# A change to a kernel

A Trainium2 kernel in Tile for eight cores. Each change is traced through the code before it is run; then its result is given, and at the end why.

## The inputs

From the reference program:

~~~python
kernel_name = 'mk_adj_resnorm_d2_adj_r2_dfb6c8'
~~~

The reference program's inputs, by name, type and shape, before any split over the cores:

~~~text
x: bfloat16 [128, 64, 384]
adj: bfloat16 [128, 64, 64]
L0_gnn_wq: bfloat16 [384, 384]
L0_gnn_bq: bfloat16 [384]
L0_gnn_wk: bfloat16 [384, 384]
L0_gnn_bk: bfloat16 [384]
L0_gnn_wv: bfloat16 [384, 384]
L0_gnn_bv: bfloat16 [384]
L0_gnn_wo: bfloat16 [384, 384]
L0_gnn_bo: bfloat16 [384]
L0_gnn_w1: bfloat16 [384, 1536]
L0_gnn_b1: bfloat16 [1536]
L0_gnn_w2: bfloat16 [1536, 384]
L0_gnn_b2: bfloat16 [384]
L0_gnn_alpha1: bfloat16 [384]
L0_gnn_gamma1: bfloat16 [384]
L0_gnn_alpha2: bfloat16 [384]
L0_gnn_gamma2: bfloat16 [384]
L1_gnn_Wl: bfloat16 [2, 384, 384]
L1_gnn_bl: bfloat16 [2, 384]
L1_gnn_Ws: bfloat16 [2, 384, 384]
L1_gnn_bs: bfloat16 [2, 384]
L1_gnn_Wr: bfloat16 [2, 384, 384]
L1_gnn_br: bfloat16 [2, 384]
L1_gnn_ln_w: bfloat16 [2, 384]
L1_gnn_ln_b: bfloat16 [2, 384]
~~~

## The kernel

This version passes the check below.

~~~python
import concourse.tile as tile
import concourse.bass as bass
from concourse import mybir
from concourse.kernels.custom_comms.mesh import tile_mesh_allgather_device
BF = mybir.dt.bfloat16
F32 = mybir.dt.float32
ACTF = mybir.ActivationFunctionType
ALU = mybir.AluOpType
AX = mybir.AxisListType
D = 384
NP = 4
SHARD = ("core_a", "core_b", "hbm")
def input_shard_spec():
    return {"x": (SHARD, None, None), "adj": (SHARD, None, None)}
SCHED = """
q0*10 a0 a1 q1*4 a0 q1*2 a0 q1*2 a0 q1*2 a1 a2 a1 w*2 a1 a0 w*2 m
a2 a3 a2 a1 w*2 a2 w*2 f0*3 a2 f0*2 a3 f0*2 a3 f0*2 a3 f0*3 y0 a3 y0 y1 f1*4 y0 y1 f1*4 y1 f1*4
w*10 g00 y2 g01 g00*2 y2 g00 y3 g01*2 g00 y2 g01 g00 y3 g02 g01 y3
g10 g02*2 g01 g03 g02 g10*2 g11 g02 g10 g03*2 g02 g10 g11*2 g03 g11 g12 g03 g10 g11 g03 g12*2 g13 g11 g12 g13*2 g12 g13 g12 g13 g13
g00 g01 g02 g03 g10 g11 g12 g13 m
"""
def bc(ap, axis, n):
    a = ap.unsqueeze(axis)
    shape = list(a.shape)
    shape[axis] = n
    return a.to_broadcast(shape)
def kernel(tc: tile.TileContext, ins: dict, outs: list) -> None:
    nc = tc.nc
    out = outs[0].rearrange("b n d -> (b n) d")
    x = ins["x"].rearrange("b n d -> (b n) d")
    adj = ins["adj"]
    V, S, G, T = nc.vector, nc.scalar, nc.gpsimd, nc.tensor
    SC_ATT = 48 ** -0.5
    SC_GNN = 384 ** -0.5
    group = [list(range(8))]
    with tc.sbuf_pool(name="cst", bufs=1) as cst, tc.sbuf_pool(name="act", bufs=1) as act, tc.sbuf_pool(
        name="wk", bufs=2
    ) as wk, tc.psum_pool(name="ps", bufs=1) as ps:
        TAGS = {"m": 3, "s": 2, "t": 1, "o": 2}
        def P1(shape, dt, nm, tag="m"):
            return ps.tile(shape, dt, tag=tag, bufs=TAGS[tag], name=nm)
        NOSYNC = mybir.DependencyInfo(mybir.DependencyClass.NoSync, mybir.DependencyReason.DATA)
        x_sb = act.tile([128, 8, D], BF, name="x_sb")
        xr = x.rearrange("(t p) d -> p t d", p=128)
        nc.sync.dma_start(out=x_sb[:, 0:2, :], in_=xr[:, 0:2, :])
        nc.sync.dma_start(out=x_sb[:, 2:4, :], in_=xr[:, 2:4, :])
        def wload(nm, src, eng, kt=3, raw=False):
            if raw:
                t = wk.tile([128, kt, src.shape[1]], BF, name=nm, tag="raw", bufs=6)
            else:
                t = cst.tile([128, kt, src.shape[1]], BF, name=nm)
            eng.dma_start(out=t[:], in_=src.rearrange("(k p) d -> p k d", p=128))
            return t
        rows = cst.tile([32, 128], BF, name="rows")
        V.memset(rows[:], 0.0)
        wq_d = wload("wq_d", ins["L0_gnn_wq"], nc.scalar, raw=True)
        wk_d = wload("wk_d", ins["L0_gnn_wk"], nc.scalar, raw=True)
        for k, nm in enumerate(("L0_gnn_bq", "L0_gnn_bk", "L0_gnn_bv")):
            nc.scalar.dma_start(
                out=rows[4 * k:4 * k + 4].rearrange("p (h c) -> p h c", h=2)[:, :, 0:48],
                in_=ins[nm].rearrange("(p h c) -> p h c", h=2, c=48),
            )
        for nm, r0, n in (("L0_gnn_b1", 12, 12), ("L0_gnn_alpha1", 24, 3), ("L0_gnn_gamma1", 27, 3)):
            nc.scalar.dma_start(out=rows[r0:r0 + n], in_=ins[nm].rearrange("(r c) -> r c", c=128))
        adjA = cst.tile([128, NP, 2, 64], BF, name="adjA")
        adjr = adj.rearrange("(q s) i j -> s i q j", s=2)
        for s in range(2):
            nc.sync.dma_start(out=adjA[s * 64:(s + 1) * 64].rearrange("p a g j -> p (a g) j"), in_=adjr[s])
        wv_d = wload("wv_d", ins["L0_gnn_wv"], nc.sync)
        wo_p = cst.tile([128, 4, D], BF, name="wo_p")
        V.memset(wo_p[:], 0.0)
        wor = ins["L0_gnn_wo"].rearrange("(p h c) d -> h c p d", h=2, c=48)
        for hh in range(2):
            nc.sync.dma_start(out=wo_p[hh * 64:hh * 64 + 48], in_=wor[hh])
        rows2 = cst.tile([6, 128], BF, name="rows2")
        nc.scalar.dma_start(out=rows2[0:3], in_=ins["L1_gnn_ln_w"][0].rearrange("(r c) -> r c", c=128))
        nc.scalar.dma_start(out=rows2[3:6], in_=ins["L1_gnn_ln_b"][0].rearrange("(r c) -> r c", c=128))
        def brow(nm, src):
            t = cst.tile([128, D], BF, name=nm)
            nc.sync.dma_start(out=t[:], in_=(src if isinstance(src, bass.AP) else src[:]).partition_broadcast(128))
            return t
        bo_r = brow("bo_r", ins["L0_gnn_bo"])
        nc.sync.dma_start(out=x_sb[:, 4:8, :], in_=xr[:, 4:8, :])
        al1_r = brow("al1_r", ins["L0_gnn_alpha1"])
        ga1_r = brow("ga1_r", ins["L0_gnn_gamma1"])
        b2_r = brow("b2_r", ins["L0_gnn_b2"])
        w1 = wload("w1", ins["L0_gnn_w1"], nc.sync)
        wg_raw = []
        for l in range(2):
            for c in ("Wl", "Ws", "Wr"):
                wg_raw.append(wload(f"raw{c}{l}", ins[f"L1_gnn_{c}"][l], nc.sync, raw=True))
        w2 = wload("w2", ins["L0_gnn_w2"], nc.sync, kt=12)
        al2_r = brow("al2_r", ins["L0_gnn_alpha2"])
        ga2_r = brow("ga2_r", ins["L0_gnn_gamma2"])
        blr = cst.tile([128, 2, D], BF, name="blr")
        bs_row = cst.tile([1, 2, D], BF, name="bs_row")
        for l in range(2):
            nc.sync.dma_start(out=blr[0:64, l, :], in_=ins["L1_gnn_bl"][l].partition_broadcast(64))
            nc.sync.dma_start(out=blr[64:128, l, :], in_=ins["L1_gnn_br"][l].partition_broadcast(64))
        nc.sync.dma_start(out=bs_row[:], in_=ins["L1_gnn_bs"][:].unsqueeze(0))
        lnw_r = brow("lnw_r", ins["L1_gnn_ln_w"][1])
        lnb_r = brow("lnb_r", ins["L1_gnn_ln_b"][1])
        ident = cst.tile([128, 128], BF, name="ident")
        G.memset(ident[:], 0.0)
        G.affine_select(out=ident[:], in_=ident[:], compare_op=ALU.not_equal, fill=1.0, base=0,
                        pattern=[[-1, 128]], channel_multiplier=1)
        neghalf = cst.tile([128, 8], F32, name="neghalf")
        V.memset(neghalf[:], -0.5)
        ones = cst.tile([1, 128], BF, name="ones")
        V.memset(ones[:], 1.0)
        wq_p = cst.tile([128, 3, 8, 64], BF, name="wq_p")
        wk_p = cst.tile([128, 3, 8, 64], BF, name="wk_p")
        V.memset(wq_p[:, :, :, 48:64], 0.0)
        V.memset(wk_p[:, :, :, 48:64], 0.0)
        vbd = [cst.tile([128, 16, 2, 64], BF, name=f"vbd{i}") for i in range(2)]
        for t in vbd:
            V.memset(t[:], 0.0)
        V.tensor_copy(out=wq_p[:, :, :, 0:48], in_=wq_d[:].rearrange("p k (h c) -> p k h c", c=48))
        V.tensor_copy(out=wk_p[:, :, :, 0:48], in_=wk_d[:].rearrange("p k (h c) -> p k h c", c=48))
        pv_ps = P1([128, 38], BF, "pv_ps")
        T.transpose(pv_ps[:, 0:32], rows[:], ident[0:32, 0:32])
        T.transpose(pv_ps[:, 32:38], rows2[:], ident[0:6, 0:6])
        pv = cst.tile([128, 38], F32, name="pv")
        V.tensor_copy(out=pv[:], in_=pv_ps[:])
        bqs = cst.tile([128, 4], F32, name="bqs")
        V.tensor_scalar(out=bqs[:], in0=pv[:, 0:4], scalar1=SC_ATT, scalar2=None, op0=ALU.mult)
        bvT = cst.tile([128, 4], BF, name="bvT")
        V.tensor_copy(out=bvT[:], in_=pv[:, 8:12])
        BQ, BK, B1, AL1, GA1, LW, LB = 0, 4, 12, 24, 27, 32, 35
        ca_ps = P1([128, D], F32, "ca_ps")
        for hp in range(4):
            T.matmul(ca_ps[:], lhsT=bvT[:, hp:hp + 1].to_broadcast([128, 128]), rhs=wo_p[:, hp, :],
                     start=hp == 0, stop=hp == 3)
        c_att = cst.tile([128, D], BF, name="c_att")
        V.tensor_tensor(out=c_att[:], in0=ca_ps[:], in1=bo_r[:], op=ALU.add)
        gb_r = cst.tile([128, D], BF, name="gb_r")
        G.tensor_tensor(out=gb_r[:], in0=ga1_r[:], in1=b2_r[:], op=ALU.add)
        def pow_rstd(v, n, nm):
            r = wk.tile([128, n], F32, name=nm + "r")
            G.tensor_tensor(out=r[:], in0=v[:], in1=neghalf[:, 0:n], op=ALU.pow)
            return r
        def rstd_of(var_ap, n, mulc, eps, nm):
            v = wk.tile([128, n], F32, name=nm + "v")
            V.tensor_scalar(out=v[:], in0=var_ap, scalar1=mulc, scalar2=eps, op0=ALU.mult, op1=ALU.add)
            return pow_rstd(v, n, nm)
        x1T = [act.tile([128, 3, 512], BF, name=f"x1T{c}") for c in range(2)]
        x1b = act.tile([128, 8, D], BF, name="x1b")
        st8 = {}
        xTs, QKs = {}, {}
        def qkv(c):
            xT = wk.tile([128, 3, 512], BF, name="xT", bufs=2)
            xTs[c] = xT
            for p in range(2):
                xp = P1([128, 3, 256], BF, "xT_ps")
                for g in range(2):
                    for k in range(3):
                        T.transpose(xp[:, k, g * 128:(g + 1) * 128], x_sb[:, c * 4 + p * 2 + g, k * 128:(k + 1) * 128], ident[:])
                V.tensor_copy(out=xT[:, :, p * 256:(p + 1) * 256], in_=xp[:])
                yield
            QK = wk.tile([128, 2, 4, 512], BF, name="QK", tag="big", bufs=2)
            QKs[c] = QK
            QT, KT = QK[:, 0], QK[:, 1]
            for m in range(4):
                for (W, O, eng) in ((wq_p, QT, 0), (wk_p, KT, 1)):
                    qp = P1([128, 512], F32, "qk_ps")
                    for k in range(3):
                        T.matmul(qp[:], lhsT=W[:, k, 2 * m:2 * m + 2, :].rearrange("p h c -> p (h c)"), rhs=xT[:, k, :],
                                 start=k == 0, stop=k == 2)
                    if eng == 0:
                        S.activation(out=O[:, m, :], in_=qp[:], func=ACTF.Identity, bias=bqs[:, m:m + 1], scale=SC_ATT)
                    else:
                        V.tensor_scalar(out=O[:, m, :], in0=qp[:], scalar1=pv[:, BK + m:BK + m + 1], scalar2=None, op0=ALU.add)
                    yield
        def attn(pr):
            c, pp = pr // 2, pr % 2
            t0 = pp * 256
            vb = vbd[pr % 2]
            for g in range(2):
                vp = P1([128, 384], F32, "v_ps")
                for s in range(2):
                    tk = t0 + g * 128 + s * 64
                    for k in range(3):
                        for hh in range(2):
                            T.matmul(
                                vp[hh * 64:(hh + 1) * 64, s * 192:(s + 1) * 192],
                                lhsT=xTs[c][:, k, tk:tk + 64],
                                rhs=wv_d[:, k, :].rearrange("p (a h c) -> p a h c", h=2, c=48)[:, :, hh, :],
                                start=k == 0, stop=k == 2)
                for hh in range(2):
                    S.copy(out=vb[hh * 64:(hh + 1) * 64, g * 8:(g + 1) * 8, hh, 0:48],
                           in_=vp[hh * 64:(hh + 1) * 64].rearrange("p (a c) -> p a c", c=48))
            sp = [P1([128, 8, 64], F32, f"s_ps{hh}", "s") for hh in range(2)]
            for hh in range(2):
                T.matmul(sp[hh][:].rearrange("p (g h) j -> p g h j", g=2), lhsT=ident[:], rhs=bc(adjA[:, pr], 2, 4),
                         start=True, stop=False, skip_group_check=True)
            for g in range(2):
                for hp in range(4):
                    for s in range(2):
                        tk = t0 + g * 128 + s * 64
                        for hh in range(2):
                            T.matmul(
                                sp[hh][s * 64:(s + 1) * 64, g * 4 + hp, :],
                                lhsT=QKs[c][:, 0][hh * 64:hh * 64 + 48, hp, tk:tk + 64],
                                rhs=QKs[c][:, 1][hh * 64:hh * 64 + 48, hp, tk:tk + 64],
                                start=False, stop=True, skip_group_check=True)
            mx = wk.tile([128, 2, 8], F32, name="mx")
            ee = wk.tile([128, 8, 2, 64], BF, name="ee")
            su = wk.tile([128, 16], F32, name="su")
            for hh in range(2):
                V.tensor_reduce(out=mx[:, hh, :], in_=sp[hh][:], axis=AX.X, op=ALU.max, negate=True)
                for a in range(8):
                    st8["exp"] = S.activation(out=ee[:, a, hh, :], in_=sp[hh][:, a, :], func=ACTF.Exp,
                                              bias=mx[:, hh, a:a + 1])
            V.tensor_reduce(out=su[:], in_=ee[:].rearrange("p a h j -> p (a h) j"), axis=AX.X, op=ALU.add)
            rc = wk.tile([128, 16], BF, name="rc")
            with nc.allow_low_precision("bf16 softmax weights"):
                V.reciprocal(out=rc[:], in_=su[:])
            Pm = wk.tile([128, 16, 64], BF, name="Pm")
            V.tensor_tensor(out=Pm[:], in0=ee[:].rearrange("p a h j -> p (a h) j"), in1=bc(rc[:], 2, 64), op=ALU.mult)
            yield
            ptp = P1([128, 8, 128], BF, "pt_ps", "t")
            for a in range(8):
                T.transpose(ptp[:, a, :], Pm[:, 2 * a:2 * a + 2].rearrange("p h j -> p (h j)"), ident[:])
            PT = wk.tile([128, 8, 128], BF, name="PT")
            V.tensor_copy(out=PT[:], in_=ptp[:])
            yield
            ssq = wk.tile([128, 2], F32, name="ssq")
            cTs = []
            r1s = []
            for g in range(2):
                t = pr * 2 + g
                cp = P1([128, 4, 128], F32, "c_ps", "o")
                for hp in range(4):
                    for s in range(2):
                        T.matmul(cp[:, hp, s * 64:(s + 1) * 64], lhsT=vb[:, g * 8 + s * 4 + hp].rearrange("p h c -> p (h c)"),
                                 rhs=PT[:, g * 4 + hp, s * 64:(s + 1) * 64], start=True, stop=True)
                cT = wk.tile([128, 4, 128], BF, name="cT", bufs=4)
                S.copy(out=cT[:], in_=cp[:])
                cTs.append(cT)
            yield
            for g in range(2):
                t = pr * 2 + g
                cT = cTs[g]
                xc = wk.tile([128, D], BF, name="xc", tag="p384", bufs=8)
                G.tensor_tensor(out=xc[:], in0=x_sb[:, t], in1=c_att[:], op=ALU.add)
                op_ = P1([128, D], F32, "o_ps", "o")
                for hp in range(4):
                    T.matmul(op_[:], lhsT=cT[:, hp, :], rhs=wo_p[:, hp, :], start=hp == 0, stop=hp == 3)
                r1 = wk.tile([128, D], BF, name="r1", tag="v384", bufs=16)
                V.tensor_tensor(out=r1[:], in0=op_[:], in1=xc[:], op=ALU.add)
                jk = wk.tile([128, D], BF, name="jk", tag="jk", bufs=1)
                S.activation(out=jk[:], in_=r1[:], func=ACTF.Square, accum_out=ssq[:, g:g + 1])
                r1s.append(r1)
            rs = rstd_of(ssq[:], 2, 1.0 / D, 1e-6, "rs1")
            xns = []
            for g in range(2):
                xn = wk.tile([128, D], BF, name="xn", tag="v384", bufs=16)
                V.tensor_scalar(out=xn[:], in0=r1s[g][:], scalar1=rs[:, g:g + 1], scalar2=None, op0=ALU.mult)
                xns.append(xn)
            yield
            xnp = P1([128, 3, 256], BF, "xn_ps", "t")
            for g in range(2):
                t = pr * 2 + g
                xn = xns[g]
                for k in range(3):
                    T.transpose(xnp[:, k, g * 128:(g + 1) * 128], xn[:, k * 128:(k + 1) * 128], ident[:])
                xa = wk.tile([128, D], BF, name="xa", tag="p384", bufs=8)
                G.tensor_tensor(out=xa[:], in0=xn[:], in1=al1_r[:], op=ALU.mult)
                G.tensor_tensor(out=x1b[:, t], in0=xa[:], in1=gb_r[:], op=ALU.add)
            for k in range(3):
                V.tensor_scalar(out=x1T[c][:, k, t0:t0 + 256], in0=xnp[:, k, :], scalar1=pv[:, AL1 + k:AL1 + k + 1],
                                scalar2=pv[:, GA1 + k:GA1 + k + 1], op0=ALU.mult, op1=ALU.add)
        def masks():
            m2 = cst.tile([128, 64], BF, name="m2")
            m3 = cst.tile([128, 64], BF, name="m3")
            id64 = cst.tile([128, 64], BF, name="id64")
            G.memset(m2[:], 1.0)
            G.memset(m3[:], 1.0)
            G.affine_select(out=m2[:], in_=m2[:], compare_op=ALU.is_gt, fill=0.0, base=0, pattern=[[-1, 64]], channel_multiplier=1)
            G.affine_select(out=m3[:], in_=m3[:], compare_op=ALU.is_gt, fill=0.0, base=64, pattern=[[1, 64]], channel_multiplier=-1)
            V.tensor_copy(out=m2[64:128], in_=m3[64:128])
            V.tensor_copy(out=id64[0:64], in_=ident[0:64, 0:64])
            V.tensor_copy(out=id64[64:128], in_=ident[64:128, 64:128])
            adjUL = cst.tile([128, NP * 2 * 2, 64], BF, name="adjUL")
            adjD = cst.tile([128, NP * 2, 64], BF, name="adjD")
            aT_ps = P1([128, NP, 2, 128], BF, "aT_ps")
            for p in range(NP):
                for g in range(2):
                    for c in range(2):
                        T.transpose(aT_ps[c * 64:(c + 1) * 64, p, g, :], adjA[:, p, g, :], ident[:])
            V.tensor_tensor(out=adjUL[:], in0=aT_ps[:].rearrange("p a g (s i) -> p (a g s) i", s=2), in1=bc(m2[:], 1, 16), op=ALU.mult)
            G.tensor_tensor(out=adjD[:], in0=adjA[:].rearrange("p a g j -> p (a g) j"), in1=bc(id64[:], 1, 8), op=ALU.mult)
            mk.update(adjUL=adjUL, adjD=adjD)
            yield
        mk = {}
        wT = [cst.tile([128, 3, D], BF, name=f"wT{i}") for i in range(6)]
        def gw():
            for i in range(6):
                for k in range(3):
                    wp = P1([128, 3, 128], BF, "w_ps")
                    for o in range(3):
                        T.transpose(wp[:, o, :], wg_raw[i][:, o, k * 128:(k + 1) * 128], ident[:])
                    (S.copy if k == 0 else V.tensor_copy)(out=wT[i][:, k, :], in_=wp[:].rearrange("p a b -> p (a b)"))
                    yield
        h0 = act.tile([128, 8, D], BF, name="h0")
        hT = [[wk.tile([128, 3, 256], BF, name=f"hT{l}_{p}", tag="hT", bufs=8) for p in range(NP)] for l in range(2)]
        fTs = {}
        def ff1(c):
            fT = wk.tile([128, 12, 512], BF, name="fT", tag="big", bufs=2)
            fTs[c] = fT
            for m in range(12):
                fp = P1([128, 512], F32, "f_ps")
                for k in range(3):
                    T.matmul(fp[:], lhsT=w1[:, k, m * 128:(m + 1) * 128], rhs=x1T[c][:, k, :], start=k == 0, stop=k == 2)
                st8["silu"] = S.activation(out=fT[:, m, :], in_=fp[:], func=ACTF.Silu, bias=pv[:, B1 + m:B1 + m + 1])
                tc.add_manual_dep(st8["silu"].ins, st8["exp"].ins.name, NOSYNC, reason="act table order")
                yield
        def ff2(pr):
            fT = fTs[pr // 2]
            ssq2 = wk.tile([128, 2], F32, name="ssq2")
            r2s = []
            for g in range(2):
                t = pr * 2 + g
                tk = (pr % 2) * 256 + g * 128
                f2 = P1([128, D], F32, "f2_ps", "o")
                for m in range(12):
                    T.matmul(f2[:], lhsT=fT[:, m, tk:tk + 128], rhs=w2[:, m, :], start=m == 0, stop=m == 11)
                r2 = wk.tile([128, D], BF, name="r2", tag="v384", bufs=16)
                V.tensor_tensor(out=r2[:], in0=f2[:], in1=x1b[:, t], op=ALU.add)
                jk = wk.tile([128, D], BF, name="jk2", tag="jk", bufs=1)
                S.activation(out=jk[:], in_=r2[:], func=ACTF.Square, accum_out=ssq2[:, g:g + 1])
                r2s.append(r2)
                if g == 0:
                    yield
            rs = rstd_of(ssq2[:], 2, 1.0 / D, 1e-6, "rs2")
            mv = wk.tile([128, 2, 2], F32, name="mv")
            ys = []
            for g in range(2):
                t = pr * 2 + g
                xg = wk.tile([128, D], BF, name="xg", tag="p384", bufs=8)
                G.tensor_tensor(out=xg[:], in0=x_sb[:, t], in1=ga2_r[:], op=ALU.add)
                y = wk.tile([128, D], BF, name="y", tag="v384", bufs=16)
                V.scalar_tensor_tensor(out=y[:], in0=r2s[g][:], scalar=rs[:, g:g + 1], in1=al2_r[:], op0=ALU.mult, op1=ALU.mult)
                y2 = wk.tile([128, D], BF, name="y2", tag="v384", bufs=16)
                V.tensor_tensor(out=y2[:], in0=y[:], in1=xg[:], op=ALU.add)
                st = wk.tile([128, 6], F32, name="st", bufs=4)
                V.bn_stats(out=st[:], in_=y2[:])
                V.bn_aggr(out=mv[:, g, :], in_=st[:])
                ys.append(y2)
            rl = rstd_of(mv[:, :, 1], 2, 1.0, 1e-5, "rl")
            for g in range(2):
                t = pr * 2 + g
                V.tensor_scalar(out=h0[:, t], in0=ys[g][:], scalar1=mv[:, g, 0:1], scalar2=rl[:, g:g + 1],
                                op0=ALU.subtract, op1=ALU.mult)
            yield
            hp_ = P1([128, 3, 256], BF, "h_ps", "t")
            for g in range(2):
                t = pr * 2 + g
                for k in range(3):
                    T.transpose(hp_[:, k, g * 128:(g + 1) * 128], h0[:, t, k * 128:(k + 1) * 128], ident[:])
            V.tensor_copy(out=hT[0][pr][:], in_=hp_[:])
        outr = out.rearrange("(r t p) d -> t p r d", r=8, p=128)
        def gnn(l, pr):
            Wl, Ws, Wr = wT[l * 3:(l + 1) * 3]
            h = hT[l][pr]
            up = P1([128, 2, 64], F32, "u_ps", "s")
            for k in range(3):
                for g in range(2):
                    for s in range(2):
                        tk = g * 128 + s * 64
                        T.matmul(up[s * 64:(s + 1) * 64, g, :], lhsT=h[:, k, tk:tk + 64], rhs=h[:, k, tk:tk + 64],
                                 start=k == 0 and g == 0, stop=k == 2, skip_group_check=True)
            nm = wk.tile([128, 2], F32, name="nm")
            V.tensor_reduce(out=nm[:], in_=up[:], axis=AX.X, op=ALU.max)
            nms = wk.tile([128, 2], F32, name="nms")
            V.tensor_scalar(out=nms[:], in0=nm[:], scalar1=-SC_GNN, scalar2=None, op0=ALU.mult)
            e = wk.tile([128, 2, 64], BF, name="e")
            z = wk.tile([128, 2], F32, name="z")
            for g in range(2):
                ei = S.activation(out=e[:, g, :], in_=up[:, g, :], func=ACTF.Exp, bias=nms[:, g:g + 1], scale=SC_GNN,
                                  accum_out=z[:, g:g + 1])
                tc.add_manual_dep(ei.ins, st8["silu"].ins.name, NOSYNC, reason="act table order")
            yield
            hlrs = []
            for g in range(2):
                tk = g * 128
                hlr = wk.tile([128, 2, D], BF, name="hlr", bufs=6)
                hlrs.append(hlr)
                for s in range(2):
                    lr = P1([128, D], F32, "lr_ps")
                    for k in range(3):
                        for ci, W in enumerate((Wl, Wr)):
                            T.matmul(lr[ci * 64:(ci + 1) * 64, :], lhsT=h[:, k, tk + s * 64:tk + s * 64 + 64], rhs=W[:, k, :],
                                     start=k == 0, stop=k == 2)
                    V.tensor_tensor(out=hlr[:, s, :], in0=lr[:], in1=blr[:, l, :], op=ALU.add)
                yield
            ep = P1([128, 2, 128], BF, "e_ps", "t")
            for g in range(2):
                for c in range(2):
                    T.transpose(ep[c * 64:(c + 1) * 64, g, :], e[:, g, :], ident[:])
            UL = wk.tile([128, 2, 128], BF, name="UL")
            V.tensor_tensor(out=UL[:], in0=ep[:],
                            in1=mk["adjUL"][:, pr * 4:pr * 4 + 4, :].rearrange("p (g s) i -> p g (s i)", g=2), op=ALU.mult)
            dl = wk.tile([128, 64], BF, name="dl", bufs=1)
            sd = wk.tile([128, 2], F32, name="sd")
            dg = wk.tile([128, 2], F32, name="dg")
            for g in range(2):
                V.scalar_tensor_tensor(out=dl[:], in0=e[:, g, :], scalar=1.0, in1=mk["adjD"][:, pr * 2 + g, :],
                                       op0=ALU.mult, op1=ALU.mult, accum_out=dg[:, g:g + 1])
            for g in range(2):
                V.scalar_tensor_tensor(out=dl[:], in0=e[:, g, :], scalar=1.0, in1=adjA[:, pr, g, :],
                                       op0=ALU.mult, op1=ALU.mult, accum_out=sd[:, g:g + 1])
            den = wk.tile([128, 2], F32, name="den")
            V.scalar_tensor_tensor(out=den[:], in0=z[:], scalar=1e-10, in1=sd[:], op0=ALU.mult, op1=ALU.add)
            den2 = wk.tile([128, 2], F32, name="den2")
            V.tensor_tensor(out=den2[:], in0=den[:], in1=den[:], op=ALU.mult)
            yield
            mv = wk.tile([128, 2, 2], F32, name="mvg")
            cs = []
            for g in range(2):
                tk = g * 128
                hlr = hlrs[g]
                hs_ps = P1([128, D], F32, "hs_ps")
                T.matmul(hs_ps[:], lhsT=ones[:], rhs=bs_row[:, l, :], start=True, stop=False)
                for k in range(3):
                    T.matmul(hs_ps[:], lhsT=h[:, k, tk:tk + 128], rhs=Ws[:, k, :], start=False, stop=k == 2)
                hsd = wk.tile([128, D], BF, name="hsd", bufs=4)
                S.activation(out=hsd[:], in_=hs_ps[:], func=ACTF.Identity, scale=dg[:, g:g + 1])
                cx = P1([128, D], F32, "cx_ps", "o")
                T.matmul(cx[:], lhsT=ident[:], rhs=hsd[:], start=True, stop=False, skip_group_check=True)
                for s in range(2):
                    T.matmul(cx[s * 64:(s + 1) * 64, :], lhsT=UL[:, g, s * 64:(s + 1) * 64], rhs=hlr[:, s, :],
                             start=False, stop=True, skip_group_check=True)
                st = wk.tile([128, 6], F32, name="stg", bufs=4)
                V.bn_stats(out=st[:], in_=cx[:])
                V.bn_aggr(out=mv[:, g, :], in_=st[:])
                cs.append(cx)
            vv = wk.tile([128, 2], F32, name="vv")
            V.scalar_tensor_tensor(out=vv[:], in0=den2[:], scalar=1e-12, in1=mv[:, :, 1], op0=ALU.mult, op1=ALU.add)
            rl = pow_rstd(vv, 2, "rlg")
            nmr = wk.tile([128, 2], F32, name="nmr")
            V.scalar_tensor_tensor(out=nmr[:], in0=mv[:, :, 0], scalar=-1.0, in1=rl[:], op0=ALU.mult, op1=ALU.mult)
            ns = []
            for g in range(2):
                n_ = wk.tile([128, D], BF, name="n_", tag="v384", bufs=16)
                S.activation(out=n_[:], in_=cs[g][:], func=ACTF.Identity, scale=rl[:, g:g + 1], bias=nmr[:, g:g + 1])
                ns.append(n_)
            yield
            if l == 0:
                np_ = P1([128, 3, 256], BF, "n_ps", "t")
                for g in range(2):
                    for k in range(3):
                        T.transpose(np_[:, k, g * 128:(g + 1) * 128], ns[g][:, k * 128:(k + 1) * 128], ident[:])
                for k in range(3):
                    S.activation(out=hT[1][pr][:, k, :], in_=np_[:, k, :], func=ACTF.Relu,
                                 scale=pv[:, LW + k:LW + k + 1], bias=pv[:, LB + k:LB + k + 1])
                return
            E = V if pr == NP - 1 else G
            mf = wk.tile([128, 2, 2], F32, name="mvf")
            ys = []
            for g in range(2):
                t = pr * 2 + g
                q1 = wk.tile([128, D], BF, name="q1", tag="p384", bufs=8)
                E.tensor_tensor(out=q1[:], in0=ns[g][:], in1=lnw_r[:], op=ALU.mult)
                q2 = wk.tile([128, D], BF, name="q2", tag="p384", bufs=8)
                E.tensor_tensor(out=q2[:], in0=q1[:], in1=lnb_r[:], op=ALU.add)
                y = wk.tile([128, D], BF, name="yf", tag="v384", bufs=16)
                V.scalar_tensor_tensor(out=y[:], in0=q2[:], scalar=0.0, in1=h0[:, t], op0=ALU.max, op1=ALU.add)
                st = wk.tile([128, 6], F32, name="stf", bufs=4)
                V.bn_stats(out=st[:], in_=y[:])
                V.bn_aggr(out=mf[:, g, :], in_=st[:])
                ys.append(y)
            rf = rstd_of(mf[:, :, 1], 2, 1.0, 1e-5, "rlf")
            fin = wk.tile([128, 2, D], BF, name="fin", bufs=2)
            fall = wk.tile([128, 2, 8, D], BF, name="fall", tag="big", bufs=2)
            for g in range(2):
                V.tensor_scalar(out=fin[:, g], in0=ys[g][:], scalar1=mf[:, g, 0:1], scalar2=rf[:, g:g + 1],
                                op0=ALU.subtract, op1=ALU.mult)
            for g in range(2):
                tile_mesh_allgather_device(tc, fall[:, g], fin[:, g], "R p f -> S p R f", replica_groups=group)
                nc.sync.dma_start(out=outr[pr * 2 + g], in_=fall[:, g])
        gens = {"w": gw(), "m": masks()}
        for c in range(2):
            gens[f"q{c}"] = qkv(c)
            gens[f"f{c}"] = ff1(c)
        for p in range(NP):
            gens[f"a{p}"] = attn(p)
            gens[f"y{p}"] = ff2(p)
            for l in range(2):
                gens[f"g{l}{p}"] = gnn(l, p)
        for tok in SCHED.split():
            n, _, k = tok.partition("*")
            for _ in range(int(k or 1)):
                next(gens[n], None)
        for g_ in gens.values():
            assert next(g_, 0) == 0
~~~

## The check

Each version is built for the chip and then run in the instruction-level simulator with its race detector on. The run must end, and the outputs must be finite and agree with the reference within bounds. A version can fail by a data race, a semaphore race, a deadlock, NaN or inf, wrong values, a read of memory that it has not written, or a refusal by the build. The simulator fills memory that was never written with NaN and refuses most reads of bytes that still belong to an earlier tile. Tile gives a tile its slot at its first write; tiles of one tag take their slots in the order in which the code first writes them, while other ready work may be reordered; a deadlock over slots is found when the kernel is built.

## Change 1, to the kernel above

~~~diff
--- before.py
+++ after.py
@@ -1,7 +1,7 @@
 import concourse.tile as tile
 import concourse.bass as bass
 from concourse import mybir
-from concourse.kernels.custom_comms.mesh import tile_mesh_allgather_device
+from concourse.libnrt import PhysicalAddress, get_dma_mask_from_physical, logical_to_physical_core_id
 BF = mybir.dt.bfloat16
 F32 = mybir.dt.float32
 ACTF = mybir.ActivationFunctionType
@@ -15,8 +15,10 @@
 SCHED = """
 q0*10 a0 a1 q1*4 a0 q1*2 a0 q1*2 a0 q1*2 a1 a2 a1 w*2 a1 a0 w*2 m
 a2 a3 a2 a1 w*2 a2 w*2 f0*3 a2 f0*2 a3 f0*2 a3 f0*2 a3 f0*3 y0 a3 y0 y1 f1*4 y0 y1 f1*4 y1 f1*4
-w*10 g00 y2 g01 g00*2 y2 g00 y3 g01*2 g00 y2 g01 g00 y3 g02 g01 y3
-g10 g02*2 g01 g03 g02 g10*2 g11 g02 g10 g03*2 g02 g10 g11*2 g03 g11 g12 g03 g10 g11 g03 g12*2 g13 g11 g12 g13*2 g12 g13 g12 g13 g13
+w*10 g00 y2 g01 g00*2 y2 g00 y3 g01*2 g00 y2 g01 g00 y3 g10 g01 y3
+"""
+SCHED2 = """
+g10*2 g02 g01 g11 g10 g02*2 g10 g11*2 g03 g02 g11 g10 g03*2 g02 g11 g10 g03 g12 g11 g02 g03 g12*2 g11 g13 g03 g12 g13*2 g12 g13 g12 g13 g12 g13 g13
 g00 g01 g02 g03 g10 g11 g12 g13 m
 """
 def bc(ap, axis, n):
@@ -44,17 +46,16 @@
         xr = x.rearrange("(t p) d -> p t d", p=128)
         nc.sync.dma_start(out=x_sb[:, 0:2, :], in_=xr[:, 0:2, :])
         nc.sync.dma_start(out=x_sb[:, 2:4, :], in_=xr[:, 2:4, :])
-        def wload(nm, src, eng, kt=3, raw=False):
-            if raw:
-                t = wk.tile([128, kt, src.shape[1]], BF, name=nm, tag="raw", bufs=6)
-            else:
+        def wload(nm, src, eng, kt=3, t=None):
+            if t is None:
                 t = cst.tile([128, kt, src.shape[1]], BF, name=nm)
-            eng.dma_start(out=t[:], in_=src.rearrange("(k p) d -> p k d", p=128))
+            eng.dma_start(out=t[:, :, :], in_=src.rearrange("(k p) d -> p k d", p=128))
             return t
         rows = cst.tile([32, 128], BF, name="rows")
         V.memset(rows[:], 0.0)
-        wq_d = wload("wq_d", ins["L0_gnn_wq"], nc.scalar, raw=True)
-        wk_d = wload("wk_d", ins["L0_gnn_wk"], nc.scalar, raw=True)
+        wqk_d = wk.tile([128, 2, 3, D], BF, name="wqk_d", tag="big", bufs=2)
+        wq_d = wload("wq_d", ins["L0_gnn_wq"], nc.scalar, t=wqk_d[:, 0])
+        wk_d = wload("wk_d", ins["L0_gnn_wk"], nc.scalar, t=wqk_d[:, 1])
         for k, nm in enumerate(("L0_gnn_bq", "L0_gnn_bk", "L0_gnn_bv")):
             nc.scalar.dma_start(
                 out=rows[4 * k:4 * k + 4].rearrange("p (h c) -> p h c", h=2)[:, :, 0:48],
@@ -85,10 +86,11 @@
         ga1_r = brow("ga1_r", ins["L0_gnn_gamma1"])
         b2_r = brow("b2_r", ins["L0_gnn_b2"])
         w1 = wload("w1", ins["L0_gnn_w1"], nc.sync)
+        wg_all = wk.tile([128, 6, 3, D], BF, name="wg_all", tag="big2", bufs=1)
         wg_raw = []
         for l in range(2):
-            for c in ("Wl", "Ws", "Wr"):
-                wg_raw.append(wload(f"raw{c}{l}", ins[f"L1_gnn_{c}"][l], nc.sync, raw=True))
+            for ci, c in enumerate(("Wl", "Ws", "Wr")):
+                wg_raw.append(wload(f"raw{c}{l}", ins[f"L1_gnn_{c}"][l], nc.sync, t=wg_all[:, l * 3 + ci]))
         w2 = wload("w2", ins["L0_gnn_w2"], nc.sync, kt=12)
         al2_r = brow("al2_r", ins["L0_gnn_alpha2"])
         ga2_r = brow("ga2_r", ins["L0_gnn_gamma2"])
@@ -115,8 +117,8 @@
         vbd = [cst.tile([128, 16, 2, 64], BF, name=f"vbd{i}") for i in range(2)]
         for t in vbd:
             V.memset(t[:], 0.0)
-        V.tensor_copy(out=wq_p[:, :, :, 0:48], in_=wq_d[:].rearrange("p k (h c) -> p k h c", c=48))
-        V.tensor_copy(out=wk_p[:, :, :, 0:48], in_=wk_d[:].rearrange("p k (h c) -> p k h c", c=48))
+        V.tensor_copy(out=wq_p[:, :, :, 0:48], in_=wq_d.rearrange("p k (h c) -> p k h c", c=48))
+        V.tensor_copy(out=wk_p[:, :, :, 0:48], in_=wk_d.rearrange("p k (h c) -> p k h c", c=48))
         pv_ps = P1([128, 38], BF, "pv_ps")
         T.transpose(pv_ps[:, 0:32], rows[:], ident[0:32, 0:32])
         T.transpose(pv_ps[:, 32:38], rows2[:], ident[0:6, 0:6])
@@ -246,7 +248,7 @@
                 op_ = P1([128, D], F32, "o_ps", "o")
                 for hp in range(4):
                     T.matmul(op_[:], lhsT=cT[:, hp, :], rhs=wo_p[:, hp, :], start=hp == 0, stop=hp == 3)
-                r1 = wk.tile([128, D], BF, name="r1", tag="v384", bufs=16)
+                r1 = wk.tile([128, D], BF, name="r1", tag="v384", bufs=14)
                 V.tensor_tensor(out=r1[:], in0=op_[:], in1=xc[:], op=ALU.add)
                 jk = wk.tile([128, D], BF, name="jk", tag="jk", bufs=1)
                 S.activation(out=jk[:], in_=r1[:], func=ACTF.Square, accum_out=ssq[:, g:g + 1])
@@ -254,7 +256,7 @@
             rs = rstd_of(ssq[:], 2, 1.0 / D, 1e-6, "rs1")
             xns = []
             for g in range(2):
-                xn = wk.tile([128, D], BF, name="xn", tag="v384", bufs=16)
+                xn = wk.tile([128, D], BF, name="xn", tag="v384", bufs=14)
                 V.tensor_scalar(out=xn[:], in0=r1s[g][:], scalar1=rs[:, g:g + 1], scalar2=None, op0=ALU.mult)
                 xns.append(xn)
             yield
@@ -325,7 +327,7 @@
                 f2 = P1([128, D], F32, "f2_ps", "o")
                 for m in range(12):
                     T.matmul(f2[:], lhsT=fT[:, m, tk:tk + 128], rhs=w2[:, m, :], start=m == 0, stop=m == 11)
-                r2 = wk.tile([128, D], BF, name="r2", tag="v384", bufs=16)
+                r2 = wk.tile([128, D], BF, name="r2", tag="v384", bufs=14)
                 V.tensor_tensor(out=r2[:], in0=f2[:], in1=x1b[:, t], op=ALU.add)
                 jk = wk.tile([128, D], BF, name="jk2", tag="jk", bufs=1)
                 S.activation(out=jk[:], in_=r2[:], func=ACTF.Square, accum_out=ssq2[:, g:g + 1])
@@ -339,9 +341,9 @@
                 t = pr * 2 + g
                 xg = wk.tile([128, D], BF, name="xg", tag="p384", bufs=8)
                 G.tensor_tensor(out=xg[:], in0=x_sb[:, t], in1=ga2_r[:], op=ALU.add)
-                y = wk.tile([128, D], BF, name="y", tag="v384", bufs=16)
+                y = wk.tile([128, D], BF, name="y", tag="v384", bufs=14)
                 V.scalar_tensor_tensor(out=y[:], in0=r2s[g][:], scalar=rs[:, g:g + 1], in1=al2_r[:], op0=ALU.mult, op1=ALU.mult)
-                y2 = wk.tile([128, D], BF, name="y2", tag="v384", bufs=16)
+                y2 = wk.tile([128, D], BF, name="y2", tag="v384", bufs=14)
                 V.tensor_tensor(out=y2[:], in0=y[:], in1=xg[:], op=ALU.add)
                 st = wk.tile([128, 6], F32, name="st", bufs=4)
                 V.bn_stats(out=st[:], in_=y2[:])
@@ -384,7 +386,7 @@
             hlrs = []
             for g in range(2):
                 tk = g * 128
-                hlr = wk.tile([128, 2, D], BF, name="hlr", bufs=6)
+                hlr = wk.tile([128, 2, D], BF, name="hlr", bufs=5)
                 hlrs.append(hlr)
                 for s in range(2):
                     lr = P1([128, D], F32, "lr_ps")
@@ -442,7 +444,7 @@
             V.scalar_tensor_tensor(out=nmr[:], in0=mv[:, :, 0], scalar=-1.0, in1=rl[:], op0=ALU.mult, op1=ALU.mult)
             ns = []
             for g in range(2):
-                n_ = wk.tile([128, D], BF, name="n_", tag="v384", bufs=16)
+                n_ = wk.tile([128, D], BF, name="n_", tag="v384", bufs=14)
                 S.activation(out=n_[:], in_=cs[g][:], func=ACTF.Identity, scale=rl[:, g:g + 1], bias=nmr[:, g:g + 1])
                 ns.append(n_)
             yield
@@ -464,7 +466,7 @@
                 E.tensor_tensor(out=q1[:], in0=ns[g][:], in1=lnw_r[:], op=ALU.mult)
                 q2 = wk.tile([128, D], BF, name="q2", tag="p384", bufs=8)
                 E.tensor_tensor(out=q2[:], in0=q1[:], in1=lnb_r[:], op=ALU.add)
-                y = wk.tile([128, D], BF, name="yf", tag="v384", bufs=16)
+                y = wk.tile([128, D], BF, name="yf", tag="v384", bufs=14)
                 V.scalar_tensor_tensor(out=y[:], in0=q2[:], scalar=0.0, in1=h0[:, t], op0=ALU.max, op1=ALU.add)
                 st = wk.tile([128, 6], F32, name="stf", bufs=4)
                 V.bn_stats(out=st[:], in_=y[:])
@@ -472,13 +474,30 @@
                 ys.append(y)
             rf = rstd_of(mf[:, :, 1], 2, 1.0, 1e-5, "rlf")
             fin = wk.tile([128, 2, D], BF, name="fin", bufs=2)
-            fall = wk.tile([128, 2, 8, D], BF, name="fall", tag="big", bufs=2)
             for g in range(2):
                 V.tensor_scalar(out=fin[:, g], in0=ys[g][:], scalar1=mf[:, g, 0:1], scalar2=rf[:, g:g + 1],
                                 op0=ALU.subtract, op1=ALU.mult)
-            for g in range(2):
-                tile_mesh_allgather_device(tc, fall[:, g], fin[:, g], "R p f -> S p R f", replica_groups=group)
-                nc.sync.dma_start(out=outr[pr * 2 + g], in_=fall[:, g])
+            yield
+            cc, recv = coll["cc"], coll["cc"].sems[pr]
+            fall = falls[pr]
+            for arm in tc.SwitchCoreId([mybir.EngineType.Pool], n=128):
+                r = arm.logical % 8
+                if r:
+                    dst = logical_to_physical_core_id(arm.logical - r)
+                    cc.remote_dma(fall[:, r - 1], fin[:].rearrange("p g d -> p (g d)"), remote_sem=recv,
+                                  pid=PhysicalAddress.from_phys(dst, node_id=arm.pa.node_id).pnc, routing_id=arm.pa.rid,
+                                  dma_engine_mask=get_dma_mask_from_physical(arm.pa.phys, dst))
+                else:
+                    if pr == 0:
+                        cc.wait_entry_barrier(synchronizes=[])
+                    n = sum(get_dma_mask_from_physical(logical_to_physical_core_id(arm.logical + q), arm.pa.phys).bit_count()
+                            for q in range(1, 8))
+                    cc.wait_inc(recv, n, acquire=[fall[:]])
+            for g in range(2):
+                nc.sync.dma_start(out=outr[pr * 2 + g][:, 0], in_=fin[:, g])
+                nc.sync.dma_start(out=outr[pr * 2 + g][:, 1:8], in_=fall[:, :, g * D:(g + 1) * D])
+        coll = {}
+        falls = []
         gens = {"w": gw(), "m": masks()}
         for c in range(2):
             gens[f"q{c}"] = qkv(c)
@@ -488,9 +507,17 @@
             gens[f"y{p}"] = ff2(p)
             for l in range(2):
                 gens[f"g{l}{p}"] = gnn(l, p)
-        for tok in SCHED.split():
-            n, _, k = tok.partition("*")
-            for _ in range(int(k or 1)):
-                next(gens[n], None)
+        def drive(sched):
+            for tok in sched.split():
+                n, _, k = tok.partition("*")
+                for _ in range(int(k or 1)):
+                    next(gens[n], None)
+        drive(SCHED)
+        for p, (tag, bufs) in enumerate((("big", 2), ("big", 2), ("big2", 1), ("fall", 1))):
+            falls.append(wk.tile([128, 7, 2 * D], BF, name=f"fall{p}", tag=tag, bufs=bufs))
+            G.memset(falls[p][:], 0.0)
+        with tc.collective(replica_groups=group, shared_outs=[f[:] for f in falls], sems=NP) as cc:
+            coll["cc"] = cc
+            drive(SCHED2)
         for g_ in gens.values():
             assert next(g_, 0) == 0
~~~

### Trace

1. The diff, hunk by hunk.
 - Import: the all-gather helper goes; physical-address helpers come in.
 - `SCHED`: the last line is cut, its `g02` becomes `g10`, and a new `SCHED2` orders the remaining `gnn` calls.
 - `wload`: takes a destination view `t`; `wq_d` and `wk_d` become halves of `wqk_d` (tag `big`).
 - `wg_all` (tag `big2`, bufs 1) replaces six `raw` tiles.
 - `wq_d.rearrange` and `wk_d.rearrange` drop the `[:]`.
 - `v384` goes from 16 to 14 slots; `hlr` from 6 to 5.
 - `gnn` gains a yield after `fin`, then `remote_dma` into `fall[:, r - 1]`, a receiver wait, and two output DMAs per g.
 - Driver: `drive(SCHED)`, four `fall` tiles with memsets, a collective with `sems=NP`, `drive(SCHED2)`.

2. Weight loads. `wqk_d[:, 0]` is [128, 3, 384], and `t[:, :, :]` matches the source view "p k d". `wg_all[:, l * 3 + ci]` has the same shape, and `wg_raw[i][:, o, k * 128:(k + 1) * 128]` indexes it as before. All six parts are written by DMA before `gw()` reads them. Shapes and names close.

3. Space, in bytes per partition.
 - `cst`: rows 256, adjA 1024, wv_d 2304, wo_p 3072, rows2 256, eight rows 6144, w1 9216, w2 9216, blr 1536, bs_row 1536, ident 256, neghalf 32, ones 256, wq_p and wk_p 6144, vbd 8192, pv 160, bqs and bvT 64, c_att and gb_r 1536, the three masks 384, adjUL 2048, adjD 1024, wT 13824. The sum is 68480.
 - `act`: 4 * 6144 = 24576.
 - `wk`: big2 13824, xT 6144, big 24576, mx, su and rc 320, ee, Pm and PT 12288, cT 4096, p384 6144, v384 10752, jk 768, hT 12288, 23 small names at 64 = 1472, three stats names 384, e 512, hlr 7680, UL 1024, dl 128, hsd 3072, fin 3072, fall 10752. The sum is 119296.
 - Total 212352. The Trainium skill's SBUF page gives about 208 KiB usable, 212992. It fits by 640 bytes, if nothing else is reserved.

4. Slots for `big` and `big2`. `big` order is wqk_d, QK, QK, fT, fT, fall0, fall1. fall0 and fall1 (7 * 768 * 2 = 10752) fit the 12288-byte slot. All fT readers (y0 to y3, three calls each) are issued within `SCHED`, before the `fall` memsets. `w` gets 2+2+2+2+10 = 18 calls, so wg_all is fully read before fall2. These close.

5. `gnn` calls, counted by yields. Call 1 computes `up` from `h = hT[l][pr]`. Calls 2 and 3 write `hlr`. Call 4 makes `UL`. Call 5 makes `cx` and `n_`. Call 6, for l = 0, runs `S.activation(out=hT[1][pr][:, k, :], ...)`, the only write of `hT[1][pr]`. So can every `g1p` call 1 come after `g0p` call 6?

6. Pair 0. In `SCHED`, g00 appears as g00, `g00*2`, g00, g00, g00: six calls. Then comes `g10`. hT[1][0] is written before it is read. This pair closes.

7. Pair 1. In `SCHED`, g01 appears as g01, `g01*2`, g01, g01: five calls. `SCHED2` begins `g10*2 g02 g01 g11`: the sixth g01 precedes g11. This pair closes.

8. Pair 2. `SCHED` no longer holds a `g02`, since that token became `g10`. In `SCHED2`: g02 is call 1; `g02*2` is calls 2 and 3; the g02 after `g03` is call 4; the g02 after `g03*2` is call 5. The text continues `g11 g10 g03 g12 g11 g02`. So `g12` call 1 is issued after five g02 calls, and the sixth g02 is two tokens later. At g12 call 1 the line `T.matmul(up[...], lhsT=h[:, k, tk:tk + 64], rhs=h[:, k, tk:tk + 64]` reads `hT[1][2]`, which no earlier line has written.

9. Could another writer or the Tile ordering save this? `hT` tiles are only declared by `wk.tile(..., tag="hT", bufs=8)`, with no memset. hT[0] tiles are written by `V.tensor_copy(out=hT[0][pr][:]...)`, and hT[1] only by the Relu. The tag has eight slots for eight tiles, so there is no older data under that name either. Dependencies follow the order of the traced code: the later Relu is a write after the read, not its source. The suspicion holds.

10. Pair 3. g03 is call 1 after `g11*2`; `g03*2` is calls 2 and 3; the g03 before g12 is call 4; the g03 before `g12*2` is call 5. Then `g11 g13 g03`: g13 call 1 precedes g03 call 6. hT[1][3] is read before its write as well. In the original, g02 reached its sixth call and g03 its sixth before g12 and g13 respectively.

11. `hlr` with 5 slots. After `g11*2` g02 and g11 hold four; `g03*2` asks for six. The sixth waits for g02's first, freed by the `cx` matmuls of g02 call 5, next in the code. Those need one `m` slot (two of three are held by waiting `lr_ps` tiles) and the two `o` slots, freed by g10's `n_`. Other ready work may pass the waiting add, so this stalls without a cycle.

12. `v384` with 14 slots. In the `gnn` phase each pair holds two `n_` and later two `yf`, all consumed within a call or two, so at most a handful are live. In the earlier phase r1, xn, r2, y and y2 are two each per pair, and overlapping pairs stay near or under 14 at the calls' own granularity. No cycle is seen.

13. The exchange. Only arms with `arm.logical % 8 == 0` receive; the others send `fin` to slot r - 1, which suits `outr[...][:, 1:8]` for rank 0. The zeroing memsets precede the collective with `shared_outs`. Each pair has its own semaphore `cc.sems[pr]`. How `remote_dma` holds a sender until the receiver is ready, and which core's output is compared, is not in the printed lines. No fault is claimed here.

14. Weighing. The early reads of hT[1][2] and hT[1][3] are fixed by the token order and met on every schedule; g12 call 1 is first. A tile gets its slot at its first write, so the read meets a tile with no bytes of its own. The forecast is a read of never-written memory. The builder might report it as a refusal or as a wait on a slot never given, which is the lesser possibility.

Verdict before the run: it reads memory that it has not written, or goes out of bounds (chance of passing: 4 in 100).

### Result

The version read memory that it had not written, or went out of bounds.

~~~text
concourse.bass_interp.WorkerFailure: Worker process crashed during simulation: 1 (exit code 1), 2 (exit code 1), 3 (exit code 1), 4 (exit code 1), 5 (exit code 1), 6 (exit code 1), 7 (exit code 1), 8 (exit code 1)
Worker 1 raised RuntimeError: Attempt to read data for sbuf tensor hT1_2_220 (id: 54) accessed memory that's uninitialized
(The other workers' errors are in this exception's `raised`, and on stderr.)
~~~

## Trying a fix

Steps 8 and 10 found this fault: the message's `hT1_2` is `hT[1][2]` of step 8, read by g12's first call before g02's sixth writes it. Step 10's `hT[1][3]` has the same slip and is mended too. A repair must put both sixth calls ahead of their readers.

~~~diff
--- before.py
+++ after.py
@@ -19,5 +19,5 @@
 """
 SCHED2 = """
-g10*2 g02 g01 g11 g10 g02*2 g10 g11*2 g03 g02 g11 g10 g03*2 g02 g11 g10 g03 g12 g11 g02 g03 g12*2 g11 g13 g03 g12 g13*2 g12 g13 g12 g13 g12 g13 g13
+g10*2 g02 g01 g11 g10 g02*2 g10 g11*2 g03 g02 g11 g10 g03*2 g02 g11 g10 g03 g02 g12 g11 g03 g12*2 g11 g03 g13 g12 g13*2 g12 g13 g12 g13 g12 g13 g13
 g00 g01 g02 g03 g10 g11 g12 g13 m
 """
~~~

The sixth g02 call now precedes g12 and the sixth g03 call precedes g13, so both Relu writes come first. Call counts stay six for l = 0 and seven for l = 1, and tile sizes are unchanged. The moved calls take the `t` slot briefly, after their `n_` tiles exist, and an `hT` slot, of which there are eight for eight tiles, so no slot cycle is expected. The main risk is the exchange, which the early stop may have hidden: a race between a send and the receiver's memset, or a wrong count. Chance of passing: 82 in 100.

The patched version passed the check.

The run confirms that the new token order passes the whole check, the exchange included; it was not run on a chip. It does not prove the `g03` move alone, since no run tested the two moves apart. The patch cures the fault: each Relu write now stands before its reader in the traced code. It takes back nothing of the change, and gives up only tracing `g12` and `g13` ahead of those writes. Moving their first calls behind those writes in `SCHED2` would give the same order between write and read (not run).

## Why change 1 failed

The rule comes from the code and the message: a generator's instructions exist only once its call has run, and dependencies follow that order. A later Relu therefore cannot be the source of an earlier matmul. In the original kernel the tokens put six `g02` calls before the first `g12`, and six `g03` calls before the first `g13`.

On a chip. The result would be harmed (not run): the code makes the attention logits `up` of pair 2 from bytes the Relu had not written. Later `g12` calls read after `g02` completes, so those logits, and what is computed from them, are the wrong part of pair 2; pair 3 has the same slip.

The trace in hindsight. The forecast was right. Steps 8 and 9 decided it, and the count of five `g02` calls holds on recount. Step 10 named the same slip for pair 3; no run shows it alone, and the patched version mends it too. The space sum of step 3, 212352 bytes, recounts, and reaching the simulator settles its doubt and the slot doubts of steps 11 and 12 for that order. Step 12 rested on a guess ("near or under 14"), step 13 on left-out lines; the pass of the patched version bears out its "No fault is claimed here" in the simulator. Step 14's lesser alternative, a builder refusal, did not occur.

To carry over. When a hand-written token schedule that steps generators is reordered, count each producer's calls up to its writing call and confirm they come before the consumer's first call that reads what was written, for every index.
